# A change to a kernel

A Trainium2 kernel in raw Bass. Each change is traced through the code before it is run; then its result is given, and at the end why.

## The inputs

From the reference program:

~~~python
kernel_name = 'mk_flamingo_gated_d1_seqx_r4_070a16'
~~~

The reference program's inputs, by name, type and shape:

~~~text
x: float32 [16, 112, 256]
ctx_1024: float32 [16, 375, 256]
mask_BxS2_if0: int32 [16, 375]
g_xattn: float32 [1]
g_ffn: float32 [1]
L0_xattn_Wq: float32 [256, 256]
L0_xattn_Wk: float32 [256, 256]
L0_xattn_Wv: float32 [256, 256]
L0_xattn_Wo: float32 [256, 256]
L0_xattn_bo: float32 [256]
L0_ffn_ln_w: float32 [256]
L0_ffn_ln_b: float32 [256]
L0_ffn_router_w: float32 [256, 8]
L0_ffn_gate_w: float32 [8, 256, 512]
L0_ffn_up_w: float32 [8, 256, 512]
L0_ffn_down_w: float32 [8, 512, 256]
L0_ffn_sh_gate: float32 [256, 512]
L0_ffn_sh_up: float32 [256, 512]
L0_ffn_sh_down: float32 [512, 256]
~~~

## The kernel

This version passes the check below. Parts that the changes do not touch are left out, as marked.

~~~python
from contextlib import ExitStack
import concourse.bass as bass
from concourse import mybir
F32 = mybir.dt.float32
BF16 = mybir.dt.bfloat16
I32 = mybir.dt.int32
U32 = mybir.dt.uint32
ALU = mybir.AluOpType
ACT = mybir.ActivationFunctionType
AX = mybir.AxisListType
B, S, D = 16, 112, 256
NK = 375
H, HD = 16, 16
E, FF = 8, 512
EPS = 1e-5
P = 128
T = B * S
KC = D // P
FC = FF // P
KEY_CHUNKS = [(0, 128), (128, 128), (256, NK - 256)]
HH = H // 2
PARTS = 3
K_PARTS = [0, 1, 2, 0, 1, 0]
Q_PARTS = [0, 0, 0, 1, 1, 2]
NPAIR = len(K_PARTS)
ROWS = NPAIR * HD
SHIFT_ROWS = 2
STACK = ROWS + SHIFT_ROWS
VW = HD + 1
HQ = HH * S
NB = 4 * S // 32
G, GB = 4, 4
GT = GB * S
TILES = (T + E * (P - 1)) // P
XROW = D + 1
NOBODY = 1 << 20
def build(nc, x, ctx, g_xattn, g_ffn, Wq, Wk, Wv, Wo, bo, ln_w, ln_b, router_w, gate_w, up_w, down_w,
          sh_gate, sh_up, sh_down, out):
    stack = ExitStack()
    with stack:
        def sem(name):
            return stack.enter_context(nc.semaphore(name))
        def sb(name, shape, dt=F32, scope=stack):
            return scope.enter_context(nc.sbuf_tensor(name, shape, dt))
        def bank(name, n=1):
            return stack.enter_context(nc.psum_tensor(name, [P, n * 512], F32))
        def need(eng, s, count):
            if not (isinstance(count, int) and count <= 0):
# ... lines 49 to 62 stand in the diff
        su = sb("su", [P, KC, FF])
        sd = sb("sd", [P, FC, D])
        rw = sb("rw", [P, KC, E])
# ... lines 66 to 68 left out
        gates = sb("gates", [P, 2])
# ... lines 70 to 77 left out
        negmax = sb("negmax", [S, H])
        mparts = sb("mparts", [S, H, SHIFT_ROWS], BF16)
        lower = sb("lower", [S, S])
        ones = sb("ones", [S, P])
# ... lines 82 to 110 stand in the diff
        scaled = sb("scaled", [P, NB, 32], scope=s1)
# ... lines 112 to 117 stand in the diff
        xe = sb("xe", [S, B, XROW], scope=s2)
        silu = [sb(f"silu{p}", [P, GT], scope=s2) for p in range(2)]
        hT = sb("hT", [P, FC, GT], scope=s2)
# ... lines 121 to 127 left out
        before = sb("before", [S, B + 1, E], scope=s2)
# ... lines 129 to 142 left out
        gact = sb("gact", [P, FF], scope=s2)
        hrow = sb("hrow", [P, FF], scope=s2)
        hrT = sb("hrT", [P, FC, P], scope=s2)
# ... lines 146 to 156 stand in the diff
        w2_in = sem("w2_in")
# ... lines 158 to 175 stand in the diff
        xn_ok, xt_done, xt_ok = sem("xn_ok"), sem("xt_done"), sem("xt_ok")
# ... lines 177 to 184 stand in the diff
        mt_done, mt_ok = sem("mt_done"), sem("mt_ok")
        sc_done, exp_ok, pv_done = sem("sc_done"), sem("exp_ok"), sem("pv_done")
        turned_ok, rec_ok, scaled_ok, att_ok = sem("turned_ok"), sem("rec_ok"), sem("scaled_ok"), sem("att_ok")
        wo_done, x2_ok = sem("wo_done"), sem("x2_ok")
        const_ok, s2_init, s2_fill = sem("const_ok"), sem("s2_init"), sem("s2_fill")
# ... lines 190 to 208 left out
        def stats(ve, first):
# ... lines 210 to 213 left out
            nc.vector.tensor_tensor(tmp[:, cols], me, mo, ALU.subtract).then_inc(lnv, 1)
            nc.vector.tensor_tensor(var[:, cols], ve_, vo, ALU.add).then_inc(lnv, 1)
            ve.wait_ge(lnv, first + 3)
# ... lines 217 to 219 left out
            ve.wait_ge(lnv, first + 6)
            nc.vector.scalar_tensor_tensor(out=var[:, cols], in0=tmp[:, cols], scalar=0.25, in1=var[:, cols],
# ... lines 222 to 227 stand in the diff
                src = ctx[bass.ds(b, 1)]
                sp.dma_start(cin[p][:, 0:2, :], src[:, 0:256, :].rearrange("a (c p) d -> p (a c) d", p=P))\
# ... lines 230 to 290 stand in the diff
                    sp.dma_start(kst[p][row:row + n * HD, hh * HH * NK:(hh + 1) * HH * NK],
                                 src[:, 0:n].rearrange("a t d e k -> (a t d) (e k)")).then_inc(k_in[p][hh], 16)
                    row += n * HD
# ... lines 294 to 312 stand in the diff
                sp.dma_start(out_rows[:, bass.ds(GB * g, GB), :], xall[:, bass.ds(GB * g, GB), :]).then_inc(resid_out, 16)
            def load_rows(t, p):
                need(sp, xst_done, t - 1)
                need(sp, who_ok, t - 1)
                sp.dma_start(xs[p][:, :], xs_dram[bass.ds(t * P, P), :]).then_inc(xs_in[p], 16)
            sp.wait_ge(scat, 16 * B)
# ... lines 319 to 325 left out
        def _(pe):
            def tr(out_, in_, n):
                return nc.tensor.transpose(out_, in_, ident[0:n, 0:n])
# ... lines 329 to 338 left out
            for g in range(4):
                for o in range(KC):
                    mm = tr((b3, b4)[g // 2][:, (g % 2) * D + o * P:(g % 2) * D + (o + 1) * P],
                            woX[:, o, g].rearrange("p j two d -> p (j two d)"), P)
# ... lines 343 to 382 stand in the diff
                    if bb == 0:
                        need(pe, xt_ok, i)
                    for k in range(KC):
# ... lines 386 to 398 left out
                project_q(0, o)
# ... lines 400 to 412 stand in the diff
                need(pe, x2_ok, b - 2 + hh)
                for h in range(HH):
                    hd = hh * HH + h
                    mm = nc.tensor.transpose(b7.bitcast(BF16)[ROWS:STACK, h * S:(h + 1) * S], mparts[:, hd, :],
                                             identb[0:S, 0:S])
                mm.then_inc(mt_done, 1)
            def scores(b, p, hh, c):
                n = 6 * b + 3 * hh + c
# ... lines 421 to 437 stand in the diff
                        for j in range(4):
                            h = 4 * g + j
                            col = (2 * hh + g) * S
                            mm = nc.tensor.matmul(b6[32 * j:32 * j + VW, col:col + S], vst[p][0:n, c, hh * HH + h, :],
                                                  pT[hh][0:n, c, h * S:(h + 1) * S], start=(c == 0), stop=(c == 2))
                mm.then_inc(pv_done, 1)
            def output(b, turns):
                pe.wait_ge(att_ok, b + 1)
                pe.wait_ge(mt_ok, turns)
                for g in range(4):
# ... lines 448 to 487 stand in the diff
                pe.wait_ge(xfb_ok, g + 1)
                need(pe, y_ok, 2 * g - 2)
                for k in range(KC):
# ... lines 491 to 516 left out
            def down(g, last=False):
                pe.wait_ge(h_ok, FC * g + FC)
                for j in range(2):
# ... lines 520 to 524 left out
                    for i in range(2):
                        for f in range(FC):
                            at = (2 * j + i) * S
# ... lines 528 to 616 left out
        def _(act):
            def copy(o, i_, scale=1.0):
                return nc.scalar.activation(o, i_, ACT.Copy, scale=scale)
# ... lines 620 to 628 left out
            copy(wvT[:, :, :].rearrange("p k d -> p (k d)"), b1).then_inc(wT_ok, 1)
            act.wait_ge(wT_done, 3)
            for ko in range(4):
# ... lines 632 to 666 stand in the diff
                act.wait_ge(xt_done, 2 * i + 2)
                copy(xnT[:, :, bass.ds(2 * S * i, 2 * S)], b6[:, 0:4 * S].rearrange("p (k n) -> p k n", k=KC))\
                    .then_inc(xt_ok, 1)
            def q_part(g, o):
                act.wait_ge(qmm, 2 * g + o + 1)
                need(act, q_out[o], 16 * NPAIR * g)
                copy(qp[o][:, 0, :], (b0, b1)[o][:, 0:GT]).then_inc(q1_ok, 1)
# ... lines 674 to 683 left out
            def exps(b, hh, c):
                n = KEY_CHUNKS[c][1]
                act.wait_ge(sc_done, 6 * b + 3 * hh + c + 1)
# ... lines 687 to 708 stand in the diff
                act.wait_ge(q_out[p], 16 * NPAIR * G)
# ... lines 710 to 720 stand in the diff
            def silu_chunk(g, f):
# ... lines 722 to 724 left out
                nc.scalar.activation(silu[f % 2][:, :], (b3, b5)[f % 2][:, 0:GT], ACT.Silu).then_inc(silu_ok, 1)
# ... lines 726 to 751 left out
            tile(TILES - 1, last=True)
        @block.vector
        def _(ve):
# ... lines 755 to 761 stand in the diff
                last = nc.vector.tensor_copy(woX[:, o, :, :, 0, :], wraw[:, 3, o, :].rearrange("p (g j d) -> p g j d", g=4, j=4))
            last.then_inc(wox_ok, 1)
# ... lines 764 to 801 stand in the diff
                need(ve, xt_done, b - 1)
                nc.vector.tensor_scalar(xn[p][:, :], xall[:, bass.ds(b, 1), :].rearrange("p a n -> p (a n)"),
                                        mean[:, bass.ds(b, 1)], rstd[:, bass.ds(b, 1)],
                                        ALU.subtract, ALU.mult).then_inc(xn_ok, 1)
# ... lines 806 to 812 left out
            def q_rest(g, o):
                ve.wait_ge(q1_ok, 2 * g + o + 1)
                need(ve, q3_ok, 2 * g - 1 + o)
                nc.vector.tensor_tensor(qr[o][:, :], (b0, b1)[o][:, 0:GT], qp[o][:, 0, :], ALU.subtract).then_inc(qr_ok, 1)
            for o in range(2):
                q_rest(0, o)
# ... lines 819 to 831 stand in the diff
                ve.wait_ge(red, 16 * b + (hh + 1) * HH)
                need(ve, mt_done, 2 * b + hh - 1)
                nc.vector.tensor_copy(mparts[:, own, 0], negmax[:, own]).then_inc(mp1, 1)
                ve.wait_ge(mp1, 2 * b + hh + 1)
                nc.vector.tensor_tensor(mparts[:, own, 1], negmax[:, own], mparts[:, own, 0], ALU.subtract)\
                    .then_inc(mp_ok, 1)
            def turn_out(b):
                ve.wait_ge(pv_done, 2 * b + 2)
                need(ve, scaled_ok, b)
                nc.vector.transpose(turned[:, :, :].rearrange("p a n -> p (a n)"), b6[:, 0:4 * S]).then_inc(turned_ok, 1)
                ve.wait_ge(turned_ok, b + 1)
                nc.vector.reciprocal(rec[:, :], turned[:, :, HD]).then_inc(rec_ok, 1)
# ... lines 844 to 847 left out
            def add_attention(b):
                ve.wait_ge(wo_done, b + 1)
                xb = xall[:, bass.ds(b, 1), :].rearrange("p a n -> p (a n)")
                nc.vector.scalar_tensor_tensor(out=xb, in0=b7[0:S, 0:D], scalar=tanhs[0:S, 0:1], in1=xb,
# ... lines 852 to 886 stand in the diff
            def normalise(g):
                need(ve, base_ok, g)
                for i in range(GB):
                    b = bass.ds(GB * g + i, 1)
                    nc.vector.tensor_scalar(xn2[:, i, :], xall[:, b, :].rearrange("p a n -> p (a n)"), mean[:, b], rstd[:, b],
                                            ALU.subtract, ALU.mult).then_inc(xn2_ok, 1)
                need(ve, xft_done, 2 * g)
                for i in range(GB):
                    ve.wait_ge(xn2_ok, GB * g + i + 1)
# ... lines 896 to 1039 left out
        def _(pool):
# ... lines 1041 to 1044 left out
            nc.gpsimd.memset(woX[:, :, :, :, :, :], 0.0).then_inc(fill_ok, 1)
            nc.gpsimd.memset(zrow[:, 0:D], 0.0).then_inc(fill_ok, 1)
            nc.gpsimd.memset(zrow[:, D:XROW].bitcast(I32), NOBODY).then_inc(fill_ok, 1)
            nc.gpsimd.memset(mhalf[:, :], -0.5).then_inc(fill_ok, 1)
            nc.gpsimd.memset(ones[:, :], 1.0).then_inc(fill_ok, 1)
            pool.wait_ge(fill_ok, 5)
            nc.gpsimd.affine_select(out=lower[:, :], in_=ones[:, 0:S], compare_op=ALU.is_gt, fill=0.0, base=0,
                                    pattern=[[1, S]], channel_multiplier=-1).then_inc(const_ok, 1)
# ... lines 1053 to 1067 stand in the diff
            pool.wait_ge(rs_ok, 1)
            nc.gpsimd.tensor_tensor(rstd[:, :], tmp[:, :], mhalf[:, :], ALU.pow).then_inc(rs_ok, 1)
            def q_parts(g, o):
                pool.wait_ge(q2_ok, 2 * g + o + 1)
                nc.gpsimd.tensor_tensor(qp[o][:, 2, :], qr[o][:, :], qp[o][:, 1, :], ALU.subtract).then_inc(q3_ok, 1)
            for o in range(2):
                q_parts(0, o)
# ... lines 1075 to 1088 stand in the diff
            pool.wait_ge(tb_ok, 1)
            pool.wait_ge(xn_ok, B)
            nc.gpsimd.tensor_tensor(xall[:, :, :], xall[:, :, :], bo_b[:, None, :].broadcast_to([S, B, D]),
                                    ALU.add).then_inc(xb_ok, 1)
            def scale_out(b):
                pool.wait_ge(rec_ok, b + 1)
# ... lines 1095 to 1103 stand in the diff
                nc.gpsimd.memset(resid[p][:, :], 0.0).then_inc(s2_fill, 1)
# ... lines 1105 to 1176 left out
~~~

## The check

Each version is built for the chip and then run in the instruction-level simulator with its race detector on. The run must end, and the outputs must be finite and agree with the reference within bounds. A version can fail by a data race, a semaphore race, a deadlock, NaN or inf, wrong values, a read of memory that it has not written, or a refusal by the build. The simulator fills memory that was never written with NaN and refuses most reads of bytes that still belong to an earlier tile.

## Change 1, to the kernel above

~~~diff
--- before.py
+++ after.py
@@ -49,14 +49,12 @@
                 eng.wait_ge(s, count)
         k_dram = nc.dram_tensor("k_parts_dram", [B, 2, PARTS, HD, HH, NK], BF16).ap()
         q_dram = nc.dram_tensor("q_parts_dram", [B, 2, NPAIR, HD, HH, S], BF16).ap()
-        v_dram = nc.dram_tensor("v_dram", [B, P, 3 * H * VW], F32).ap()
         xs_dram = nc.dram_tensor("sorted_rows_dram", [TILES * P, XROW], F32).ap()
         resid_dram = nc.dram_tensor("resid_dram", [T, D], F32).ap()
         ident = sb("ident", [P, P])
         identb = sb("identb", [P, P], BF16)
         woT = sb("woT", [P, 4, D])
         xall = sb("xall", [S, B, D])
-        eg = sb("eg", [P, E, KC, FF])
         eu = sb("eu", [P, E, KC, FF])
         ed = sb("ed", [P, E, FC, D])
         sg = sb("sg", [P, KC, FF])
@@ -82,29 +80,26 @@
         iota_e = sb("iota_e", [S, E])
         iota_t = sb("iota_t", [P, TILES])
         start_t = sb("start_t", [P, TILES])
+        s1 = ExitStack()
+        cin = [sb(f"cin{p}", [P, 3, D], scope=s1) for p in range(2)]
+        ctxT = [sb(f"ctxT{p}", [P, KC, NK + 1], scope=s1) for p in range(2)]
+        kp = sb("kp", [P, 2, PARTS, NK], BF16, scope=s1)
+        kr = sb("kr", [P, 2, NK], scope=s1)
+        vst = [sb(f"vst{p}", [P, 3, H, VW], scope=s1) for p in range(2)]
+        wkT = sb("wkT", [P, KC, D], scope=s1)
+        wvT = sb("wvT", [P, KC, D], scope=s1)
+        zrow = sb("zrow", [P, XROW], scope=s1)
+        kst = [sb(f"kst{p}", [STACK, H * NK + 16], BF16, scope=s1) for p in range(2)]
+        qst = [sb(f"qst{p}", [STACK, H * S], BF16, scope=s1) for p in range(2)]
         s0 = ExitStack()
-        cin = [sb(f"cin{p}", [P, 3, D], scope=s0) for p in range(2)]
-        ctxT = [sb(f"ctxT{p}", [P, KC, NK + 1], scope=s0) for p in range(2)]
-        kp = [sb(f"kp{p}", [P, 2, PARTS, NK], BF16, scope=s0) for p in range(2)]
-        kr = [sb(f"kr{p}", [P, 2, NK], scope=s0) for p in range(2)]
-        vg = [sb(f"vg{p}", [P, 3, H, VW], scope=s0) for p in range(2)]
         wqT = sb("wqT", [P, KC, D], scope=s0)
-        wkT = sb("wkT", [P, KC, D], scope=s0)
-        wvT = sb("wvT", [P, KC, D], scope=s0)
-        zrow = sb("zrow", [P, XROW], scope=s0)
-        s0a = ExitStack()
-        wraw = sb("wraw", [P, 4, KC, D], scope=s0a)
-        woX = sb("woX", [P, KC, 4, 4, 2, HD], scope=s0a)
-        s0a.close()
+        wraw = sb("wraw", [P, 4, KC, D], scope=s0)
+        woX = sb("woX", [P, KC, 4, 4, 2, HD], scope=s0)
         xn = [sb(f"xn{p}", [S, D], scope=s0) for p in range(2)]
         xnT = sb("xnT", [P, KC, T], scope=s0)
         qp = [sb(f"qp{p}", [P, PARTS, GT], BF16, scope=s0) for p in range(2)]
         qr = [sb(f"qr{p}", [P, GT], scope=s0) for p in range(2)]
         s0.close()
-        s1 = ExitStack()
-        kst = [sb(f"kst{p}", [STACK, H * NK + 16], BF16, scope=s1) for p in range(2)]
-        qst = [sb(f"qst{p}", [STACK, H * S], BF16, scope=s1) for p in range(2)]
-        vst = [sb(f"vst{p}", [P, 3, H, VW], scope=s1) for p in range(2)]
         pT = [sb(f"pT{hh}", [P, 3, HQ], scope=s1) for hh in range(2)]
         turned = sb("turned", [P, NB, 32], scope=s1)
         rec = sb("rec", [P, NB], scope=s1)
@@ -112,6 +107,7 @@
         att = sb("att", [P, 4 * S], scope=s1)
         s1.close()
         s2 = ExitStack()
+        eg = sb("eg", [P, E, KC, FF], scope=s2)
         xn2 = sb("xn2", [S, GB, D], scope=s2)
         xf = sb("xf", [S, GB, D], scope=s2)
         xfT = sb("xfT", [P, KC, T], scope=s2)
@@ -146,11 +142,10 @@
         resid = [sb(f"resid{p}", [P, D], scope=s2) for p in range(2)]
         orow = [sb(f"orow{p}", [P, D], scope=s2) for p in range(2)]
         s2.close()
-        pair = [bank("pairA", 2), bank("pairB", 2)]
-        single = [bank(f"single{n}") for n in range(4)]
-        b0, b1 = pair[0][:, 0:512], pair[0][:, 512:1024]
-        b2, b3 = pair[1][:, 0:512], pair[1][:, 512:1024]
-        b4, b5, b6, b7 = (s[:, :] for s in single)
+        pair = bank("pair", 2)
+        single = [bank(f"single{n}") for n in range(2, 8)]
+        b0, b1 = pair[:, 0:512], pair[:, 512:1024]
+        b2, b3, b4, b5, b6, b7 = (s[:, :] for s in single)
         ident_z, ident_ok, identb_ok = sem("ident_z"), sem("ident_ok"), sem("identb_ok")
         fill_ok = sem("fill_ok")
         w_in = sem("w_in")
@@ -158,18 +153,10 @@
         x_in, small_in, sh_in = sem("x_in"), sem("small_in"), sem("sh_in")
         exp_in = sem("exp_in")
         zero_out = sem("zero_out")
-        ones_v = sem("ones_v")
+        ones_v, turn_base = sem("ones_v"), sem("turn_base")
         wox_ok = sem("wox_ok")
         wT_done, wT_ok = sem("wT_done"), sem("wT_ok")
         woT_done, woT_ok = sem("woT_done"), sem("woT_ok")
-        cin_in = [sem(f"cin_in{p}") for p in range(2)]
-        ct_done = sem("ct_done")
-        ct_a, ct_v = sem("ct_a"), sem("ct_v")
-        kmm, vmm = sem("kmm"), sem("vmm")
-        k1_ok, kr_ok, k2_ok, k3_ok = sem("k1_ok"), sem("kr_ok"), sem("k2_ok"), sem("k3_ok")
-        v_a, v_v = sem("v_a"), sem("v_v")
-        k_out = [sem(f"k_out{p}") for p in range(2)]
-        v_out = [sem(f"v_out{p}") for p in range(2)]
         st_ok = sem("st_ok")
         lnv = sem("lnv")
         rs_ok = sem("rs_ok")
@@ -177,8 +164,14 @@
         qmm, q1_ok, qr_ok, q2_ok, q3_ok = sem("qmm"), sem("q1_ok"), sem("qr_ok"), sem("q2_ok"), sem("q3_ok")
         q_out = [sem(f"q_out{p}") for p in range(2)]
         tanh_ok, tb_ok, xb_ok = sem("tanh_ok"), sem("tb_ok"), sem("xb_ok")
+        cin_in = [sem(f"cin_in{p}") for p in range(2)]
+        ct_done = sem("ct_done")
+        ct_a, ct_v = sem("ct_a"), sem("ct_v")
+        kmm, vmm = sem("kmm"), sem("vmm")
+        k1_ok, kr_ok, k2_ok, k3_ok = sem("k1_ok"), sem("kr_ok"), sem("k2_ok"), sem("k3_ok")
+        v_a, v_v = sem("v_a"), sem("v_v")
+        k_out = [sem(f"k_out{o}") for o in range(2)]
         k_in = [[sem(f"k_in{p}{hh}") for hh in range(2)] for p in range(2)]
-        v_in = [sem(f"v_in{p}") for p in range(2)]
         ones_k = sem("ones_k")
         smax, red = sem("smax"), sem("red")
         mp1, mp_ok = sem("mp1"), sem("mp_ok")
@@ -222,6 +215,8 @@
                                            op0=ALU.mult, op1=ALU.add).then_inc(lnv, 1)
         STATS_STEPS = 7
         block = stack.enter_context(nc.Block())
+        def exists(b):
+            return not isinstance(b, int) or b < B
         @block.sync
         def _(sp):
             def load_ctx(b, p):
@@ -230,61 +225,29 @@
                     .then_inc(cin_in[p], 16)
                 sp.dma_start(cin[p][0:NK - 256, 2, :], src[:, 256:NK, :].rearrange("a p d -> (a p) d"))\
                     .then_inc(cin_in[p], 16)
+            def load_ctx_after(b, p):
+                sp.wait_ge(ct_done, 2 * b - 2)
+                load_ctx(b, p)
             def weight(dst, w):
                 return sp.dma_start(dst, w.rearrange("(k p) d -> p k d", p=P))
             weight(wraw[:, 0], Wk).then_inc(w_in, 16)
+            load_ctx(0, 0)
             weight(wraw[:, 1], Wv).then_inc(w_in, 16)
-            load_ctx(0, 0)
+            sp.dma_start(xall[:, :, :], x.rearrange("b s d -> s b d")).then_inc(x_in, 16)
             load_ctx(1, 1)
             weight(wraw[:, 2], Wq).then_inc(w2_in, 16)
             weight(wraw[:, 3], Wo).then_inc(w2_in, 16)
-            sp.dma_start(xall[:, :, :], x.rearrange("b s d -> s b d")).then_inc(x_in, 16)
             for dst, src in ((bo_b, bo), (lnw, ln_w), (lnb, ln_b)):
                 sp.dma_start(dst[:, :], src.rearrange("(a d) -> a d", a=1).broadcast_to([S, D])).then_inc(small_in, 16)
-            sp.dma_start(gates[:, 0:1], g_xattn.rearrange("(a d) -> a d", a=1).broadcast_to([P, 1]))\
-                .then_inc(small_in, 16)
-            sp.dma_start(gates[:, 1:2], g_ffn.rearrange("(a d) -> a d", a=1).broadcast_to([P, 1]))\
-                .then_inc(small_in, 16)
-            sp.wait_ge(fill_ok, 3)
-            for t in range(TILES):
-                sp.dma_start(xs_dram[t * P:(t + 1) * P, :], zrow[:, :]).then_inc(zero_out, 16)
-            def store_and_load(b, p, i, load):
-                sp.wait_ge(k3_ok, b + 1)
-                sp.dma_start(k_dram[bass.ds(b, 1)].rearrange("a h t d e k -> (d e) (a h t) k"),
-                             kp[p][:, :, :, :].rearrange("p h t k -> p (h t) k")).then_inc(k_out[p], 16)
-                sp.wait_ge(v_a, b + 1)
-                sp.wait_ge(v_v, b + 1)
-                sp.dma_start(v_dram[bass.ds(b, 1)].rearrange("a p n -> (a p) n"),
-                             vg[p][:, :, :, :].rearrange("p c h w -> p (c h w)")).then_inc(v_out[p], 16)
-                if load:
-                    sp.wait_ge(ct_done, 2 * b + 2)
-                    load_ctx(b + 2, p)
-            with sp.Fori(0, B // 2 - 1) as i:
-                for p in range(2):
-                    store_and_load(2 * i + p, p, i, True)
-                for dst, w in ((eg, gate_w), (eu, up_w), (ed, down_w)):
-                    sp.dma_start(dst[:, bass.ds(i, 1), :, :],
-                                 w[bass.ds(i, 1)].rearrange("e (k p) f -> p e k f", p=P)).then_inc(exp_in, 16)
-            for b in (B - 2, B - 1):
-                store_and_load(b, b % 2, B // 2 - 1, False)
-            for dst, w in ((eg, gate_w), (eu, up_w), (ed, down_w)):
-                sp.dma_start(dst[:, E - 1], w[E - 1].rearrange("(k p) f -> p k f", p=P)).then_inc(exp_in, 16)
-            for dst, w in ((sg, sh_gate), (su, sh_up), (sd, sh_down), (rw, router_w)):
-                weight(dst[:, :, :], w).then_inc(sh_in, 16)
-            with sp.Fori(0, G) as g:
-                for o in range(2):
-                    sp.wait_ge(q3_ok, 2 * g + o + 1)
-                    for j, part in enumerate(Q_PARTS):
-                        dst = q_dram[bass.ds(GB * g, GB), o, j].rearrange("b d e q -> (d e) b q")
-                        sp.dma_start(dst, qp[o][:, part, :].rearrange("p (b q) -> p b q", q=S))\
-                            .then_inc(q_out[o], 16)
-            for p in range(2):
-                sp.wait_ge(k_out[p], 16 * B // 2)
-                sp.wait_ge(v_out[p], 16 * B // 2)
-                sp.wait_ge(q_out[p], 16 * NPAIR * G)
-            sp.wait_ge(zero_out, 16 * TILES)
-            def load_kq(b, p, hh):
+            for n, gate in enumerate((g_xattn, g_ffn)):
+                sp.dma_start(gates[:, n:n + 1], gate.rearrange("(a d) -> a d", a=1).broadcast_to([P, 1])).then_inc(small_in, 16)
+            def store_keys(b, o):
+                sp.wait_ge(k3_ok, 2 * b + o + 1)
+                sp.dma_start(k_dram[bass.ds(b, 1), o].rearrange("a t d e k -> (d e) (a t) k"), kp[:, o, :, :])\
+                    .then_inc(k_out[o], 16)
+            def load_stack(b, p, hh):
                 need(sp, sc_done, 6 * b - 12 + 3 * hh + 3)
+                sp.wait_ge(k_out[hh], 16 * b + 16)
                 src = k_dram[bass.ds(b, 1), hh]
                 row = 0
                 for n in (3, 2, 1):
@@ -294,19 +257,57 @@
                 sp.dma_start(qst[p][0:ROWS, hh * HQ:(hh + 1) * HQ],
                              q_dram[bass.ds(b, 1), hh].rearrange("a t d e q -> (a t d) (e q)"))\
                     .then_inc(k_in[p][hh], 16)
-            def load_v(b, p):
-                need(sp, pv_done, 2 * b - 2)
-                sp.dma_start(vst[p][:, :, :, :].rearrange("p c h w -> p (c h w)"),
-                             v_dram[bass.ds(b, 1)].rearrange("a p n -> (a p) n")).then_inc(v_in[p], 16)
-            def load_batch(b, p):
-                load_kq(b, p, 0)
-                load_kq(b, p, 1)
-                load_v(b, p)
-            load_batch(0, 0)
-            load_batch(1, 1)
-            with sp.Fori(1, B // 2) as i:
-                load_batch(2 * i, 0)
-                load_batch(2 * i + 1, 1)
+            store_keys(0, 0)
+            store_keys(0, 1)
+            load_ctx_after(2, 0)
+            for g in range(G):
+                for o in range(2):
+                    sp.wait_ge(q3_ok, 2 * g + o + 1)
+                    for j, part in enumerate(Q_PARTS):
+                        dst = q_dram[GB * g:GB * g + GB, o, j].rearrange("b d e q -> (d e) b q")
+                        sp.dma_start(dst, qp[o][:, part, :].rearrange("p (b q) -> p b q", q=S)).then_inc(q_out[o], 16)
+                if g == 0:
+                    store_keys(1, 0)
+                    store_keys(1, 1)
+                    load_ctx_after(3, 1)
+            for o in range(2):
+                sp.wait_ge(q_out[o], 16 * NPAIR * G)
+            for hh in range(2):
+                load_stack(0, 0, hh)
+            for hh in range(2):
+                load_stack(1, 1, hh)
+            sp.wait_ge(fill_ok, 3)
+            with sp.Fori(0, TILES) as t:
+                sp.dma_start(xs_dram[bass.ds(t * P, P), :], zrow[:, :]).then_inc(zero_out, 16)
+            def batch(b, p):
+                if exists(b + 2):
+                    store_keys(b + 2, 0)
+                    store_keys(b + 2, 1)
+                    load_stack(b + 2, p, 0)
+                    load_stack(b + 2, p, 1)
+                if exists(b + 4):
+                    load_ctx_after(b + 4, p)
+            def expert(e):
+                for dst, w in ((eu, up_w), (ed, down_w)):
+                    sp.dma_start(dst[:, bass.ds(e, 1), :, :],
+                                 w[bass.ds(e, 1)].rearrange("e (k p) f -> p e k f", p=P)).then_inc(exp_in, 16)
+            batch(0, 0)
+            batch(1, 1)
+            with sp.Fori(1, B // 2 - 2) as i:
+                batch(2 * i, 0)
+                expert(i - 1)
+                batch(2 * i + 1, 1)
+            for b in range(B - 4, B):
+                batch(b, b % 2)
+            for e in range(B // 2 - 3, E):
+                expert(e)
+            for dst, w in ((sg, sh_gate), (su, sh_up), (sd, sh_down), (rw, router_w)):
+                weight(dst[:, :, :], w).then_inc(sh_in, 16)
+            sp.wait_ge(x2_ok, B)
+            sp.wait_ge(zero_out, 16 * TILES)
+            with sp.Fori(0, E) as e:
+                sp.dma_start(eg[:, bass.ds(e, 1), :, :],
+                             gate_w[bass.ds(e, 1)].rearrange("e (k p) f -> p e k f", p=P)).then_inc(exp_in, 16)
             out_rows = resid_dram.rearrange("(b s) d -> s b d", s=S)
             with sp.Fori(0, G) as g:
                 sp.wait_ge(y_ok, 2 * g + 2)
@@ -343,40 +344,44 @@
             mm.then_inc(woT_done, 1)
             pe.wait_ge(wT_ok, 3)
             pe.wait_ge(woT_ok, 2)
-            def turn_ctx(b, p, i):
-                pe.wait_ge(cin_in[p], 32 * i + 32)
-                for k in range(KC):
-                    need(pe, (ct_a, ct_v)[k], b)
-                    for c, (k0, n) in enumerate(KEY_CHUNKS):
-                        mm = tr((b0, b1)[k][:, k0:k0 + n], cin[p][0:n, c, k * P:(k + 1) * P], n)
-                    mm.then_inc(ct_done, 1)
-            def project(b, p):
+            def turn_ctx(b, p, i, k):
+                if k == 0:
+                    pe.wait_ge(cin_in[p], 32 * i + 32)
+                need(pe, (v_a, v_v)[k], min(b, 1) if isinstance(b, int) and b < 3 else b - 1)
+                for c, (k0, n) in enumerate(KEY_CHUNKS):
+                    mm = tr((b4, b5)[k][:, k0:k0 + n], cin[p][0:n, c, k * P:(k + 1) * P], n)
+                mm.then_inc(ct_done, 1)
+            def project_k(b, p, o):
                 pe.wait_ge(ct_a, b + 1)
                 pe.wait_ge(ct_v, b + 1)
-                for o in range(2):
-                    need(pe, kr_ok, 2 * b - 2 + o + 1)
+                need(pe, kr_ok, 2 * b - 2 + o + 1)
+                for k in range(KC):
+                    mm = nc.tensor.matmul((b4, b5)[o][:, 0:NK], wkT[:, k, o * P:(o + 1) * P], ctxT[p][:, k, 0:NK],
+                                          start=(k == 0), stop=(k == KC - 1))
+                mm.then_inc(kmm, 1)
+            def project_v(b, p, chunks, keys):
+                o = chunks[0] // 2
+                need(pe, kr_ok, keys)
+                for c in chunks:
+                    k0, n = KEY_CHUNKS[c]
                     for k in range(KC):
-                        mm = nc.tensor.matmul((b2, b3)[o][:, 0:NK], wkT[:, k, o * P:(o + 1) * P], ctxT[p][:, k, 0:NK],
-                                              start=(k == 0), stop=(k == KC - 1))
-                    mm.then_inc(kmm, 1)
-                need(pe, v_a, b)
-                need(pe, v_v, b)
-                for c, (k0, n) in enumerate(KEY_CHUNKS):
-                    for k in range(KC):
-                        mm = nc.tensor.matmul((b4, b5)[c // 2][0:n, (c % 2) * D:(c % 2 + 1) * D],
+                        mm = nc.tensor.matmul((b4, b5)[o][0:n, (c % 2) * D:(c % 2 + 1) * D],
                                               ctxT[p][:, k, k0:k0 + n], wvT[:, k, :],
                                               start=(k == 0), stop=(k == KC - 1))
-                    if c > 0:
-                        mm.then_inc(vmm, 1)
-            turn_ctx(0, 0, 0)
-            turn_ctx(1, 1, 0)
-            project(0, 0)
-            with pe.Fori(1, B // 2) as i:
-                turn_ctx(2 * i, 0, i)
-                project(2 * i - 1, 1)
-                turn_ctx(2 * i + 1, 1, i)
-                project(2 * i, 0)
-            project(B - 1, 1)
+                mm.then_inc(vmm, 1)
+            for k in range(KC):
+                turn_ctx(0, 0, 0, k)
+            for o in range(2):
+                project_k(0, 0, o)
+            for o, chunks in enumerate(((0, 1), (2,))):
+                project_v(0, 0, chunks, 1 + o)
+            for k in range(KC):
+                turn_ctx(1, 1, 0, k)
+            for o in range(2):
+                project_k(1, 1, o)
+            for k in range(KC):
+                need(pe, kr_ok, 3 + k)
+                turn_ctx(2, 0, 1, k)
             def turn_x(i):
                 for bb in range(2):
                     pe.wait_ge(xn_ok, 2 * i + bb + 1)
@@ -400,13 +405,13 @@
             with pe.Fori(1, G) as g:
                 for o in range(2):
                     project_q(g, o)
-            def max_scores(b, p, hh, heads):
+            def max_scores(b, p, heads):
                 for h in heads:
-                    n = 16 * b + hh * HH + h
-                    need(pe, red, n - 1)
-                    hd = hh * HH + h
-                    nc.tensor.matmul((b4, b5)[h % 2][0:S, 0:NK], qst[p][0:ROWS, hd * S:(hd + 1) * S],
-                                     kst[p][0:ROWS, hd * NK:(hd + 1) * NK], start=True, stop=True).then_inc(smax, 1)
+                    if h % HH == 0:
+                        pe.wait_ge(k_in[p][h // HH], 32 * (b - p) + 64)
+                    need(pe, red, 16 * b + h - 1)
+                    nc.tensor.matmul((b2, b3)[h % 2][0:S, 0:NK], qst[p][0:ROWS, h * S:(h + 1) * S],
+                                     kst[p][0:ROWS, h * NK:(h + 1) * NK], start=True, stop=True).then_inc(smax, 1)
             def turn_max(b, p, hh):
                 pe.wait_ge(mp_ok, 2 * b + hh + 1)
                 need(pe, mt_ok, 2 * b + hh)
@@ -421,17 +426,18 @@
                 k0 = KEY_CHUNKS[c][0]
                 if c == 0:
                     pe.wait_ge(mt_ok, 2 * b + hh + 1)
-                need(pe, exp_ok, n - 1)
+                need(pe, exp_ok, n)
                 for h in range(HH):
                     hd = hh * HH + h
                     at = (h // 4) * 512 + (h % 4) * S
-                    mm = nc.tensor.matmul(pair[(3 * hh + c) % 2][:, at:at + S], kst[p][:, hd * NK + k0:hd * NK + k0 + P],
+                    mm = nc.tensor.matmul(pair[:, at:at + S], kst[p][:, hd * NK + k0:hd * NK + k0 + P],
                                           qst[p][:, hd * S:(hd + 1) * S], start=True, stop=True)
                 mm.then_inc(sc_done, 1)
             def values(b, p, hh):
                 pe.wait_ge(exp_ok, 6 * b + 3 * hh + 3)
                 if hh == 0:
-                    pe.wait_ge(v_in[p], 8 * (b - p) + 16)
+                    pe.wait_ge(v_a, b + 1)
+                    pe.wait_ge(v_v, b + 1)
                     need(pe, turned_ok, b)
                 for g in range(2):
                     for c, (_, n) in enumerate(KEY_CHUNKS):
@@ -448,40 +454,55 @@
                     mm = nc.tensor.matmul(b7[0:S, 0:D], att[:, g * S:(g + 1) * S], woT[:, g, :],
                                           start=(g == 0), stop=(g == 3))
                 mm.then_inc(wo_done, 1)
-            def loaded(b, p, hh):
-                pe.wait_ge(k_in[p][hh], 32 * (b - p) + 64)
-            HEADS = [(0, 1, 2), (3, 4, 5), (6, 7)]
-            def batch(b, p, first=False, last=False):
-                for hh in range(2):
-                    for c in range(3):
-                        scores(b, p, hh, c)
-                        if not last:
-                            if c == 0:
-                                loaded(b + 1, 1 - p, hh)
-                            max_scores(b + 1, 1 - p, hh, HEADS[c])
-                        if c == 0 and hh == 0:
-                            turn_max(b, p, 1)
-                        if c == 0 and hh == 1 and not last:
-                            turn_max(b + 1, 1 - p, 0)
-                    if hh == 0 and not first:
-                        values(b - 1, 1 - p, 1)
-                    if hh == 1:
-                        values(b, p, 0)
-                        if not first:
-                            output(b - 1, 2 * b + 2 if last else 2 * b + 3)
+            def batch(b, p, i, first=False):
+                nxt = exists(b + 1)
+                keys = 2 * b + 5 if exists(b + 2) else 2 * B - 1
+                scores(b, p, 0, 0)
+                if nxt:
+                    max_scores(b + 1, 1 - p, (0, 1, 2))
+                turn_max(b, p, 1)
+                if not first:
+                    values(b - 1, 1 - p, 1)
+                if exists(b + 2):
+                    project_k(b + 2, p, 0)
+                scores(b, p, 0, 1)
+                if nxt:
+                    max_scores(b + 1, 1 - p, (3, 4, 5))
+                if exists(b + 2):
+                    project_k(b + 2, p, 1)
+                scores(b, p, 0, 2)
+                if nxt:
+                    max_scores(b + 1, 1 - p, (6, 7))
+                    project_v(b + 1, 1 - p, (0, 1), keys)
+                scores(b, p, 1, 0)
+                if nxt:
+                    max_scores(b + 1, 1 - p, (8, 9, 10))
+                    turn_max(b + 1, 1 - p, 0)
+                    project_v(b + 1, 1 - p, (2,), keys + 1)
+                scores(b, p, 1, 1)
+                if nxt:
+                    max_scores(b + 1, 1 - p, (11, 12, 13))
+                values(b, p, 0)
+                if exists(b + 3):
+                    turn_ctx(b + 3, 1 - p, i + 1 + p, 0)
+                scores(b, p, 1, 2)
+                if nxt:
+                    max_scores(b + 1, 1 - p, (14, 15))
+                if exists(b + 3):
+                    turn_ctx(b + 3, 1 - p, i + 1 + p, 1)
+                if not first:
+                    output(b - 1, 2 * b + 3 if nxt else 2 * B)
             pe.wait_ge(ones_k, 4)
-            for hh in range(2):
-                loaded(0, 0, hh)
-                max_scores(0, 0, hh, range(HH))
-                if hh == 0:
-                    turn_max(0, 0, 0)
-            batch(0, 0, first=True)
-            batch(1, 1)
-            with pe.Fori(1, B // 2 - 1) as i:
-                batch(2 * i, 0)
-                batch(2 * i + 1, 1)
-            batch(B - 2, 0)
-            batch(B - 1, 1, last=True)
+            pe.wait_ge(turn_base, 1)
+            max_scores(0, 0, range(HH))
+            turn_max(0, 0, 0)
+            batch(0, 0, 0, first=True)
+            batch(1, 1, 0)
+            with pe.Fori(1, B // 2 - 2) as i:
+                batch(2 * i, 0, i)
+                batch(2 * i + 1, 1, i)
+            for b in range(B - 4, B):
+                batch(b, b % 2, b // 2)
             values(B - 1, 1, 1)
             output(B - 1, 2 * B)
             def turn_xf(g):
@@ -632,35 +653,34 @@
                 o_, i_ = by_dim(wqT, b2)
                 mm = copy(o_[:, ko], i_[:, ko], scale=HD ** -0.5)
             mm.then_inc(wT_ok, 1)
-            def ctx_batch(b, p):
+            def put_ctx(b, p):
                 act.wait_ge(ct_done, 2 * b + 1)
                 need(act, vmm, 2 * b - 2)
-                copy(ctxT[p][:, 0, 0:NK], b0[:, 0:NK]).then_inc(ct_a, 1)
-            def parts_batch(b, p, i):
-                need(act, k_out[p], 16 * i)
-                for o in range(2):
-                    act.wait_ge(kmm, 2 * b + o + 1)
-                    copy(kp[p][:, o, 0, :], (b2, b3)[o][:, 0:NK]).then_inc(k1_ok, 1)
+                copy(ctxT[p][:, 0, 0:NK], b4[:, 0:NK]).then_inc(ct_a, 1)
+            def first_part(b, o):
+                act.wait_ge(kmm, 2 * b + o + 1)
+                need(act, k_out[o], 16 * b)
+                copy(kp[:, o, 0, :], (b4, b5)[o][:, 0:NK]).then_inc(k1_ok, 1)
+            def second_part(b, o):
+                act.wait_ge(kr_ok, 2 * b + o + 1)
+                copy(kp[:, o, 1, :], kr[:, o, :]).then_inc(k2_ok, 1)
+            def put_values(b, p):
                 act.wait_ge(vmm, 2 * b + 1)
-                need(act, v_out[p], 16 * i)
-                if isinstance(b, int) and b == 0:
-                    act.wait_ge(ones_v, 2)
-                copy(vg[p][:, 0:2, :, 0:HD], b4.rearrange("p (c h d) -> p c h d", c=2, h=H)).then_inc(v_a, 1)
-                act.wait_ge(kr_ok, 2 * b + 2)
-                copy(kp[p][:, :, 1, :], kr[p][:, :, :]).then_inc(k2_ok, 1)
-            ctx_batch(0, 0)
-            ctx_batch(1, 1)
-            parts_batch(0, 0, 0)
-            ctx_batch(2, 0)
-            parts_batch(1, 1, 0)
-            with act.Fori(1, B // 2 - 1) as i:
-                ctx_batch(2 * i + 1, 1)
-                parts_batch(2 * i, 0, i)
-                ctx_batch(2 * i + 2, 0)
-                parts_batch(2 * i + 1, 1, i)
-            ctx_batch(B - 1, 1)
-            parts_batch(B - 2, 0, B // 2 - 1)
-            parts_batch(B - 1, 1, B // 2 - 1)
+                need(act, pv_done, 2 * b - 2)
+                copy(vst[p][:, 0:2, :, 0:HD], b4.rearrange("p (c h d) -> p c h d", c=2, h=H)).then_inc(v_a, 1)
+            put_ctx(0, 0)
+            for o in range(2):
+                first_part(0, o)
+            act.wait_ge(ones_v, 2)
+            put_values(0, 0)
+            for o in range(2):
+                second_part(0, o)
+            put_ctx(1, 1)
+            for o in range(2):
+                first_part(1, o)
+            for o in range(2):
+                second_part(1, o)
+            put_ctx(2, 0)
             act.wait_ge(small_in, 80)
             nc.scalar.activation(tanhs[:, :], gates[:, :], ACT.Tanh).then_inc(tanh_ok, 1)
             with act.Fori(0, B // 2) as i:
@@ -687,22 +707,34 @@
                 if c == 0:
                     need(act, pv_done, 2 * b - 1 + hh)
                 nc.scalar.activation(pT[hh][0:n, c, :].rearrange("p (a n) -> p a n", a=2),
-                                     pair[(3 * hh + c) % 2][0:n, :].rearrange("p (a n) -> p a n", a=2)[:, :, 0:4 * S],
+                                     pair[0:n, :].rearrange("p (a n) -> p a n", a=2)[:, :, 0:4 * S],
                                      ACT.Exp).then_inc(exp_ok, 1)
             def put_max(b, p, hh):
                 act.wait_ge(mt_done, 2 * b + hh + 1)
                 need(act, sc_done, 6 * b - 12 + 3 * hh + 3)
                 copy(qst[p][ROWS:STACK, hh * HQ:(hh + 1) * HQ], b7.bitcast(BF16)[ROWS:STACK, 0:HQ])\
                     .then_inc(mt_ok, 1)
-            def batch(b, p, last=False):
+            def batch(b, p):
+                nxt = exists(b + 1)
                 exps(b, 0, 0)
                 put_max(b, p, 1)
+                if exists(b + 2):
+                    first_part(b + 2, 0)
                 exps(b, 0, 1)
+                if exists(b + 2):
+                    second_part(b + 2, 0)
+                    first_part(b + 2, 1)
                 exps(b, 0, 2)
+                if exists(b + 2):
+                    second_part(b + 2, 1)
+                if nxt:
+                    put_values(b + 1, 1 - p)
                 exps(b, 1, 0)
-                if not last:
+                if nxt:
                     put_max(b + 1, 1 - p, 0)
                 exps(b, 1, 1)
+                if exists(b + 3):
+                    put_ctx(b + 3, 1 - p)
                 exps(b, 1, 2)
             act.wait_ge(q3_ok, 2 * G)
             for p in range(2):
@@ -710,11 +742,11 @@
             put_max(0, 0, 0)
             batch(0, 0)
             batch(1, 1)
-            with act.Fori(1, B // 2 - 1) as i:
+            with act.Fori(1, B // 2 - 2) as i:
                 batch(2 * i, 0)
                 batch(2 * i + 1, 1)
-            batch(B - 2, 0)
-            batch(B - 1, 1, last=True)
+            for b in range(B - 4, B):
+                batch(b, b % 2)
             def put_xf(g):
                 act.wait_ge(xft_done, 2 * g + 1)
                 copy(xfT[:, 0, bass.ds(GT * g, GT)], b0[:, 0:GT]).then_inc(xft_a, 1)
@@ -755,7 +787,7 @@
             ve.wait_ge(ident_ok, 1)
             nc.vector.tensor_copy(identb[:, :], ident[:, :]).then_inc(identb_ok, 1)
             for p in range(2):
-                nc.vector.memset(vg[p][:, :, :, :], 1.0).then_inc(ones_v, 1)
+                nc.vector.memset(vst[p][:, :, :, :], 1.0).then_inc(ones_v, 1)
             ve.wait_ge(w2_in, 32)
             ve.wait_ge(fill_ok, 3)
             for o in range(KC):
@@ -764,38 +796,34 @@
             ve.wait_ge(woT_done, 1)
             for n in range(2):
                 nc.vector.tensor_copy(woT[:, 2 * n:2 * n + 2, :].rearrange("p g d -> p (g d)"), (b3, b4)[n]).then_inc(woT_ok, 1)
-            def ctx_batch(b, p):
+            def put_ctx(b, p):
                 ve.wait_ge(ct_done, 2 * b + 2)
                 need(ve, vmm, 2 * b - 2)
-                nc.vector.tensor_copy(ctxT[p][:, 1, 0:NK], b1[:, 0:NK]).then_inc(ct_v, 1)
-            def parts_batch(b, p, i):
-                for o in range(2):
-                    ve.wait_ge(k1_ok, 2 * b + o + 1)
-                    if o == 0:
-                        need(ve, k3_ok, b - 1)
-                    nc.vector.tensor_tensor(kr[p][:, o, :], (b2, b3)[o][:, 0:NK], kp[p][:, o, 0, :], ALU.subtract)\
-                        .then_inc(kr_ok, 1)
+                nc.vector.tensor_copy(ctxT[p][:, 1, 0:NK], b5[:, 0:NK]).then_inc(ct_v, 1)
+            def rest(b, o):
+                ve.wait_ge(k1_ok, 2 * b + o + 1)
+                need(ve, k3_ok, 2 * b - 1 + o)
+                nc.vector.tensor_tensor(kr[:, o, :], (b4, b5)[o][:, 0:NK], kp[:, o, 0, :], ALU.subtract).then_inc(kr_ok, 1)
+            def put_values(b, p):
                 ve.wait_ge(vmm, 2 * b + 2)
-                need(ve, v_out[p], 16 * i)
+                need(ve, pv_done, 2 * b - 2)
                 n = KEY_CHUNKS[2][1]
-                nc.vector.tensor_copy(vg[p][0:n, 2, :, 0:HD], b5[0:n, 0:D].rearrange("p (h d) -> p h d", h=H)).then_inc(v_v, 1)
+                nc.vector.tensor_copy(vst[p][0:n, 2, :, 0:HD], b5[0:n, 0:D].rearrange("p (h d) -> p h d", h=H)).then_inc(v_v, 1)
+            def statistics(b):
                 nc.vector.bn_stats(st[:, bass.ds(b, 1), :].rearrange("p a n -> p (a n)"),
                                    xall[:, bass.ds(b, 1), :].rearrange("p a n -> p (a n)")).then_inc(st_ok, 1)
-            ctx_batch(0, 0)
-            ctx_batch(1, 1)
+            put_ctx(0, 0)
+            for o in range(2):
+                rest(0, o)
+            ve.wait_ge(ones_v, 2)
+            put_values(0, 0)
+            put_ctx(1, 1)
+            for o in range(2):
+                rest(1, o)
+            put_ctx(2, 0)
             ve.wait_ge(x_in, 16)
-            ve.wait_ge(ones_v, 2)
-            parts_batch(0, 0, 0)
-            ctx_batch(2, 0)
-            parts_batch(1, 1, 0)
-            with ve.Fori(1, B // 2 - 1) as i:
-                ctx_batch(2 * i + 1, 1)
-                parts_batch(2 * i, 0, i)
-                ctx_batch(2 * i + 2, 0)
-                parts_batch(2 * i + 1, 1, i)
-            ctx_batch(B - 1, 1)
-            parts_batch(B - 2, 0, B // 2 - 1)
-            parts_batch(B - 1, 1, B // 2 - 1)
+            for b in range(B):
+                statistics(b)
             ve.wait_ge(st_ok, B)
             stats(ve, 0)
             def norm_x(b, p):
@@ -819,13 +847,12 @@
             with ve.Fori(1, G) as g:
                 for o in range(2):
                     q_rest(g, o)
-            def maxima(b, hh, heads=range(HH)):
+            def maxima(b, heads):
                 for h in heads:
-                    ve.wait_ge(smax, 16 * b + hh * HH + h + 1)
-                    if h == 0:
-                        need(ve, mp_ok, 2 * b + hh)
-                    hd = hh * HH + h
-                    nc.vector.tensor_reduce(negmax[:, hd:hd + 1], (b4, b5)[h % 2][0:S, 0:NK], AX.X, ALU.max,
+                    ve.wait_ge(smax, 16 * b + h + 1)
+                    if h % HH == 0:
+                        need(ve, mp_ok, 2 * b + h // HH)
+                    nc.vector.tensor_reduce(negmax[:, h:h + 1], (b2, b3)[h % 2][0:S, 0:NK], AX.X, ALU.max,
                                             negate=True).then_inc(red, 1)
             def split_max(b, hh):
                 own = slice(hh * HH, (hh + 1) * HH)
@@ -852,35 +879,44 @@
                                                op0=ALU.mult, op1=ALU.add).then_inc(x2_ok, 1)
                 ve.wait_ge(x2_ok, b + 1)
                 nc.vector.bn_stats(st[:, bass.ds(b, 1), :].rearrange("p a n -> p (a n)"), xb).then_inc(st_ok, 1)
-            def batch(b, first=False, last=False):
-                if not last:
-                    maxima(b + 1, 0)
+            def batch(b, p, first=False):
+                nxt = exists(b + 1)
+                if nxt:
+                    maxima(b + 1, (0, 1, 2))
+                if not first:
+                    turn_out(b - 1)
+                if exists(b + 2):
+                    rest(b + 2, 0)
+                if nxt:
+                    maxima(b + 1, (3, 4, 5))
+                if exists(b + 2):
+                    rest(b + 2, 1)
+                if nxt:
+                    maxima(b + 1, (6, 7))
                     split_max(b + 1, 0)
                 if not first:
-                    turn_out(b - 1)
-                if not last:
-                    maxima(b + 1, 1, range(4))
-                if not first:
                     turn_back(b - 1)
-                if not last:
-                    maxima(b + 1, 1, range(4, HH))
+                if nxt:
+                    maxima(b + 1, (8, 9, 10))
+                    put_values(b + 1, 1 - p)
+                    maxima(b + 1, (11, 12, 13, 14, 15))
                     split_max(b + 1, 1)
+                if exists(b + 3):
+                    put_ctx(b + 3, 1 - p)
                 if not first:
                     add_attention(b - 1)
-            nc.vector.memset(b6, 0.0).then_inc(ones_v, 1)
-            ve.wait_ge(ones_v, 3)
-            maxima(0, 0)
+            nc.vector.memset(b6, 0.0).then_inc(turn_base, 1)
+            maxima(0, range(HH))
             split_max(0, 0)
-            maxima(0, 1)
             split_max(0, 1)
             ve.wait_ge(xb_ok, 1)
-            batch(0, first=True)
-            batch(1)
-            with ve.Fori(1, B // 2 - 1) as i:
-                batch(2 * i)
-                batch(2 * i + 1)
-            batch(B - 2)
-            batch(B - 1, last=True)
+            batch(0, 0, first=True)
+            batch(1, 1)
+            with ve.Fori(1, B // 2 - 2) as i:
+                batch(2 * i, 0)
+                batch(2 * i + 1, 1)
+            for b in range(B - 4, B):
+                batch(b, b % 2)
             turn_out(B - 1)
             turn_back(B - 1)
             add_attention(B - 1)
@@ -1053,15 +1089,18 @@
             for dst, first, step, n in ((iota_e, E, 1, E), (iota_t, 0, 1, TILES), (start_t, 0, P, TILES)):
                 nc.gpsimd.iota(dst[:, :], pattern=[[step, n]], base=first, channel_multiplier=0,
                                allow_small_or_imprecise_dtypes=True).then_inc(const_ok, 1)
-            def parts_batch(b, p, i):
-                pool.wait_ge(k2_ok, b + 1)
-                nc.gpsimd.tensor_tensor(kp[p][:, :, 2, :], kr[p][:, :, :], kp[p][:, :, 1, :], ALU.subtract)\
-                    .then_inc(k3_ok, 1)
-            parts_batch(0, 0, 0)
-            parts_batch(1, 1, 0)
-            with pool.Fori(1, B // 2) as i:
-                parts_batch(2 * i, 0, i)
-                parts_batch(2 * i + 1, 1, i)
+            pool.wait_ge(const_ok, 4)
+            for p in range(2):
+                need(pool, ones_k, 2 * p)
+                nc.gpsimd.memset(kst[p][ROWS:STACK, :], 1.0).then_inc(ones_k, 1)
+                nc.gpsimd.memset(kst[p][0:ROWS, H * NK:H * NK + 16], 0.0).then_inc(ones_k, 1)
+            pool.wait_ge(ones_k, 4)
+            def third_part(b, o):
+                pool.wait_ge(k2_ok, 2 * b + o + 1)
+                nc.gpsimd.tensor_tensor(kp[:, o, 2, :], kr[:, o, :], kp[:, o, 1, :], ALU.subtract).then_inc(k3_ok, 1)
+            for b in range(2):
+                for o in range(2):
+                    third_part(b, o)
             pool.wait_ge(lnv, STATS_STEPS)
             pool.wait_ge(fill_ok, 4)
             nc.gpsimd.tensor_scalar(tmp[:, :], var[:, :], EPS, 1.0, ALU.add, ALU.mult).then_inc(rs_ok, 1)
@@ -1075,14 +1114,6 @@
             with pool.Fori(1, G) as g:
                 for o in range(2):
                     q_parts(g, o)
-            for p in range(2):
-                pool.wait_ge(q_out[p], 16 * NPAIR * G)
-                pool.wait_ge(k_out[p], 16 * B // 2)
-                pool.wait_ge(v_out[p], 16 * B // 2)
-            pool.wait_ge(zero_out, 16 * TILES)
-            for p in range(2):
-                nc.gpsimd.memset(kst[p][ROWS:STACK, :], 1.0).then_inc(ones_k, 1)
-                nc.gpsimd.memset(kst[p][0:ROWS, H * NK:H * NK + 16], 0.0).then_inc(ones_k, 1)
             pool.wait_ge(ones_k, 4)
             pool.wait_ge(tanh_ok, 1)
             nc.gpsimd.tensor_scalar(bo_b[:, :], bo_b[:, :], tanhs[0:S, 0:1], 0.0, ALU.mult, ALU.add).then_inc(tb_ok, 1)
@@ -1095,9 +1126,20 @@
                 need(pool, att_ok, b)
                 nc.gpsimd.tensor_tensor(scaled[:, :, :], turned[:, :, :], rec[:, :, None].broadcast_to([P, NB, 32]),
                                         ALU.mult).then_inc(scaled_ok, 1)
-            scale_out(0)
-            with pool.Fori(1, B) as b:
-                scale_out(b)
+            def batch(b):
+                if exists(b + 2):
+                    third_part(b + 2, 0)
+                scale_out(b - 1)
+                if exists(b + 2):
+                    third_part(b + 2, 1)
+            for o in range(2):
+                third_part(2, o)
+            batch(1)
+            with pool.Fori(2, B - 2) as b:
+                batch(b)
+            for b in (B - 2, B - 1):
+                batch(b)
+            scale_out(B - 1)
             pool.wait_ge(x2_ok, B)
             nc.gpsimd.iota(xe[:, :, D].bitcast(I32), pattern=[[S, B]], base=0, channel_multiplier=1).then_inc(s2_fill, 1)
             for p in range(2):
~~~

### Trace

**Step 1. Hunks in order.**
- DRAM: `v_dram` goes; `eg` moves from persistent to `s2`.
- SBUF: `cin`, `ctxT`, one `kp`, one `kr`, `vst`, `wkT`, `wvT`, `zrow`, `kst`, `qst` open `s1`. `s0` nests above them and is overlaid by `pT`, `turned`, `rec`, `scaled`, `att`.
- PSUM: one two-bank `pair` (b0, b1) and six singles; context, keys and values use b4/b5, maxima b2/b3.
- Semaphores: `turn_base` is new; `v_out` and `v_in` go; `k_out` is per half.
- sync: key stores and context loads move into the batch loop; zeroing moves; `eg` loads after `x2_ok`.
- tensor, scalar, vector: projections of b+2, values of b+1 and context of b+3 are woven into batch b.
- gpsimd: `kst` memsets come early, `third_part` joins the loop, and the waits on `q_out`, `k_out`, `v_out`, `zero_out` go.

**Step 2. Space.** Per partition, the `s1` part below `s0` is cin 6144 + ctxT 6016 + kp 4500 + kr 3000 + vst 6528 + wkT/wvT 4096 + zrow 1028 + kst 24064 + qst 7168 = 62544. `s0` is 2048 + 8192 + 4096 + 2048 + 14336 + 5376 + 3584 = 39680. The overlay is 21504 + 1792 + 56 + 1792 + 1792 = 26936, which is smaller. Persistent tensors, with the hidden `lnw`, `lnb` and `bo_b`, come to about 103.5 KB, and small ones are hidden. The total is near 206 KB, against about 208 KiB usable by the Trainium skill's SBUF page. Hidden [S, B]-sized statistics add hundreds of bytes. `eg` with `s2` sums as before. It fits, short of an exact total.

**Step 3. Does `eg` overwrite live data?** Its 32768 bytes cover cin through zrow (ending at 31312) and 1456 bytes of `kst0`. The lines are `sp.wait_ge(x2_ok, B)` and `sp.wait_ge(zero_out, 16 * TILES)`. The sixteenth `x2_ok` follows every scores, values and output. Key stores were awaited through `load_stack`. The last zrow reader is covered by the second wait.

**Step 4. Do `pT` and its neighbours hit `s0`?** `pT` lies over wqT, wraw, woX, xn and part of xnT. The scalar engine first waits `q3_ok` 2G = 8 and all of `q_out`, so every query projection has read xnT. `turned`, `scaled` and `att` also lie in xnT and come later through `pv_done`. `kst` and `qst` share bytes with nothing live early, so the early memsets need no old DMA wait. Rows 96:98 start at a quadrant, and the loads write rows 0:96 only.

**Step 5. Banks b4 and b5.** Prologue: turn_ctx(0); project_k(0) waits `ct_a`, `ct_v` 1; project_v(0) waits `kr_ok` 1 and 2. turn_ctx(1) needs `v_a`/`v_v` min(1,1)=1. turn_ctx(2) needs `kr_ok` 3+k, so the keys of batch 1 are out.
Trip b=4: project_k(6) waits `ct_a` 7. project_v(5) has keys = 13, and rest(6,0) raises `kr_ok` to 13; chunk 2 needs 14. turn_ctx(7) waits `v_a` 6, which is put_values(5).
Trip b=14: keys = 31 and 32, exactly rest(15,0) and rest(15,1). Scalar precedes vector through `k1_ok`, so two readers never meet in one bank.

**Step 6. Other banks.** Scores reuse `pair` after `need(pe, exp_ok, n)`, so a single copy is enough. Maxima alternate b2/b3, and head h waits `red` 16b+h-1, which retires head h-2. b6 is written by values only after `turn_base`; its earlier xnT readers finished before the queries. b7 keeps `x2_ok` b-1 before turn_max(b,1), and output waits `mt_ok` 2b+3.

**Step 7. SBUF reuse in the loop.** put_ctx(b+3) waits `vmm` 2b+4, so project_v(b+1) has left that ctxT. put_values(b+1) waits `pv_done` 2b, so values(b-1,1) has left that vst. `kp` half o waits `k_out[o]` 16b. `kr` waits `k3_ok` 2b-1+o, the previous subtraction of that half. The ones column of vst survives, because only 0:HD is rewritten and `ones_v` 2 is awaited on both writers.

**Step 8. DMA counts.** Can two stores mix in `k_out[o]`? Store b+1 needs `k3_ok`, hence first_part(b+1), hence `k_out[o]` at 16(b+1); they never overlap. `k_in` gains 64 per load, and the next load waits `sc_done` of the batch using that slot. `cin_in` for turn_ctx(3), (4), (15) asks 64, 96, 256, matching two DMAs each. load_ctx_after(4) waits `ct_done` 6, the end of turn_ctx(2). Chunk 2 of head 7 runs nine columns into head 8; from batch 1 on, both halves were awaited one batch earlier, and 16 padding columns serve head 15.

**Step 9. Is there a cycle?** Batch b: scores(0,0), maxima 0-2, turn_max, values(b-1,1), project_k(b+2,0). Vector does maxima, turn_out(b-1), rest(b+2,0). Scalar does exps, put_max, first_part, exps(0,1), second_part. scores(0,2) needs exps(0,1), which sits ahead of first_part(b+2,1). exps(0,2) needs that part, whose project_k is issued before scores(0,2).
gpsimd: third_part(b+2,0), then scale_out(b-1), then third_part(b+2,1); turn_out(b-1) already ran. exps(1,0) follows put_values(b+1), whose matmuls precede scores(1,0). put_ctx(b+3) precedes exps(1,2), and turn_ctx half 0 precedes scores(1,2). In the prologue first_part(2,0) wants `k_out[0]` 32, from store_keys(1,0) after query group 0, and that group needs put_ctx(2), whose load was issued earlier. No engine closes a ring.

**Step 10. Loop ends.** Tensor runs 0, 1, 2-11, 12-15, and b+3 in the dynamic part ends at 14. sync's b+4 ends at 15. gpsimd runs 1, 2-13, 14, 15, then scale_out(15). Experts are 0-4 in the loop and 5-7 after, and `exp_in` totals 16·3·8 = 384 as before. Hidden waits on an intermediate `exp_in` value cannot be checked.

**Step 11. The removed waits on gpsimd.** `q_out` and `k_out` are covered through `x2_ok`. `zero_out` is different: zero DMAs write `xs_dram`, which the later scatter (`scat`) writes too. sync still waits, but only before `eg`, and whether `x2_ok` carries that order is not traced here. Whether the scatter has its own wait, or depends on something issued after sync's wait, stands in lines left out. No printed pair of accesses is unordered; the doubt stays open.

**Step 12. Weighing.** Every printed rotation, count and loop end closes. The riskiest new access is the `eg` load over zrow, vst and kst, closed by `sp.wait_ge(x2_ok, B)` with `sp.wait_ge(zero_out, 16 * TILES)`. The main threat is a DRAM race between zeroing and scatter, if the removed wait was the only one. The forecast is a pass, with real reserve on that point.

Verdict before the run: it passes the check (chance of passing: 62 in 100).

### Result

The version deadlocked.

~~~text
DeadlockException: Deadlock detected!
simulate(): machine quiescent with 19 timeline(s) still parked — deadlock:
  core 0 I-174: parked on SemWait { wait: SyncWait { sync_type: semaphore, id: 144, ant_name: Some("k3_ok"), wait_mode: sem_ge_imm, wait_value: Some(5), wait_reg: None }, receive_overhead_ns: 0 }
  core 0 I-3264: parked on SemWait { wait: SyncWait { sync_type: semaphore, id: 158, ant_name: Some("mt_done"), wait_mode: sem_ge_imm, wait_value: Some(2), wait_reg: None }, receive_overhead_ns: 8 }
  core 0 I-3863: parked on SemWait { wait: SyncWait { sync_type: semaphore, id: 155, ant_name: Some("red"), wait_mode: sem_ge_imm, wait_value: Some(16), wait_reg: None }, receive_overhead_ns: 7 }
  core 0 I-5068: parked on SemWait { wait: SyncWait { sync_type: semaphore, id: 143, ant_name: Some("k2_ok"), wait_mode: sem_ge_imm, wait_value: Some(5), wait_reg: None }, receive_overhead_ns: 35 }
[cut]
~~~

## Why change 1 failed

Another version passed the same check. Against the failing version:

~~~diff
--- before.py
+++ after.py
@@ -494,7 +494,7 @@
                     output(b - 1, 2 * b + 3 if nxt else 2 * B)
             pe.wait_ge(ones_k, 4)
             pe.wait_ge(turn_base, 1)
-            max_scores(0, 0, range(HH))
+            max_scores(0, 0, range(H))
             turn_max(0, 0, 0)
             batch(0, 0, 0, first=True)
             batch(1, 1, 0)
@@ -851,7 +851,7 @@
                 for h in heads:
                     ve.wait_ge(smax, 16 * b + h + 1)
                     if h % HH == 0:
-                        need(ve, mp_ok, 2 * b + h // HH)
+                        need(ve, mp_ok, 2 * b - 1 + h // HH)
                     nc.vector.tensor_reduce(negmax[:, h:h + 1], (b2, b3)[h % 2][0:S, 0:NK], AX.X, ALU.max,
                                             negate=True).then_inc(red, 1)
             def split_max(b, hh):
@@ -906,7 +906,7 @@
                 if not first:
                     add_attention(b - 1)
             nc.vector.memset(b6, 0.0).then_inc(turn_base, 1)
-            maxima(0, range(HH))
+            maxima(0, range(H))
             split_max(0, 0)
             split_max(0, 1)
             ve.wait_ge(xb_ok, 1)
~~~

The constants are `H, HD = 16, 16` and `HH = H // 2`, so HH is 8. The prologue `max_scores(0, 0, range(HH))` raises `smax` to 8, and `maxima(0, range(HH))` raises `red` to 8. `split_max(0, 0)` passes on 8. `split_max(0, 1)` then waits for `red` 16, the value parked in I-3863. The tensor engine does not supply the rest. After its first score group it enters `max_scores(b + 1, 1 - p, (0, 1, 2))`, whose head 0 needs `red` 16 + 0 - 1 = 15.

The other printed waits follow. `turn_max(b, p, 1)` is never reached, so `put_max(0, 0, 1)` parks on `mt_done` 2. `project_k(2, 0, 0)` is never issued, so `third_part(2, 0)` parks on `k2_ok` 5 and `store_keys(2, 0)` on `k3_ok` 5.

Both `range(H)` edits supply sixteen heads. With them alone, head 8 would need `mp_ok` 1 before `split_max(0, 0)` runs on the same engine. The formula `2 * b - 1 + h // HH` removes that wait and still names exactly the split that last read those `negmax` columns. This is a cure. The rule comes from the code's counts, and the message agrees. The missing increments do not exist on any schedule, so a chip would hang too (not run); the Trainium skill's page on debugging hangs lists unsatisfiable semaphore waits as a cause.

The trace in hindsight. Step 9 went wrong. It opened at "Batch b: scores(0,0), maxima 0-2, turn_max" and concluded "No engine closes a ring". It assumed that batch 0's maxima were complete on entry, and its only prologue check was of `first_part(2,0)`. A ring was also too narrow a test: here the increments are simply missing.

Step 6 had the needed formula, "head h waits `red` 16b+h-1", but used it only for bank reuse. At b = 1, h = 0 it gives 15, against 8 increments from `maxima(0, range(HH))`. The removed code shows the cause: its tensor prologue looped over `hh in range(2)` with `range(HH)` heads each, and its vector prologue called `maxima(0, 0)` and `maxima(0, 1)`, while the new functions take absolute head numbers.

Step 5 traced the prologue for banks b4 and b5 only, which this tail does not use, so its counts stand. Step 10 listed the trips and loop ends without counting what the prologue hands over. Step 12's "Every printed rotation, count and loop end closes" is therefore false: the count of `red` does not close at `split_max(0, 1)`.

Step 11's doubt about `zero_out` is not this fault. The shown repair leaves that order alone, and the version with it passed the check.

To carry over. When a helper's arguments change from half plus local index to one absolute index, recount every call outside the loop, and compare each semaphore's total at the end of the prologue with the first loop waits. Then test whether a guard written for split calls still holds when one call covers both halves.
